# A change to a kernel

A Trainium2 kernel in raw Bass. Each change is traced through the code before it is run; then its result is given, and at the end why.

## The inputs

From the reference program:

~~~python
kernel_name = 'mk_xattn_seq_d1_seqx_r4_8f152c'
~~~

The reference program's inputs, by name, type and shape:

~~~text
x: float32 [8, 512, 256]
ctx_1024: float32 [8, 512, 256]
L0_xattn_scorer_logits: float32 [1, 512]
L0_xattn_ln1_g: float32 [256]
L0_xattn_ln1_b: float32 [256]
L0_xattn_c_attn_w: float32 [256, 768]
L0_xattn_c_attn_b: float32 [768]
L0_xattn_attn_proj_w: float32 [256, 256]
L0_xattn_attn_proj_b: float32 [256]
L0_xattn_lnx_g: float32 [256]
L0_xattn_lnx_b: float32 [256]
L0_xattn_q_attn_w: float32 [256, 256]
L0_xattn_q_attn_b: float32 [256]
L0_xattn_x_kv_w: float32 [256, 512]
L0_xattn_x_kv_b: float32 [512]
L0_xattn_x_proj_w: float32 [256, 256]
L0_xattn_x_proj_b: float32 [256]
L0_xattn_ln2_g: float32 [256]
L0_xattn_ln2_b: float32 [256]
L0_xattn_fc_w: float32 [256, 1024]
L0_xattn_fc_b: float32 [1024]
L0_xattn_mlp_proj_w: float32 [1024, 256]
L0_xattn_mlp_proj_b: float32 [256]
~~~

## The kernel

This version passes the check below. Parts that the changes do not touch are left out, as marked.

~~~python
from contextlib import ExitStack
import numpy as np
import concourse.bass as bass
from concourse import mybir
F32 = mybir.dt.float32
BF16 = mybir.dt.bfloat16
F32R = mybir.dt.float32r
ACT = mybir.ActivationFunctionType
ALU = mybir.AluOpType
AX = mybir.AxisListType
P = 128
NB, T, H = 8, 512, 256
NH = 16
HD = H // NH
INNER = 4 * H
EPS = 1e-5
SCALE = HD ** -0.5
TB = T // P
HC = H // P
FC = INNER // P
GH = 4
NG = NH // GH
HP = NH // HC
VW = HD + 1
VROW = NH * VW + (32 - VW)
STACK = 6 * HD
LAST = {"self": 0, "cross": 2}
KMAX = STACK + 3
KALL = KMAX + 2
STEP = 5
STEPS = -(-(P - 1) // STEP)
# ... lines 32 to 36 left out
PAIRS = FC // 2
GELU_CUBIC = 0.044715
TP = 2
COLS = {}
for _name, _n in (("ln1_g", HC), ("ln1_b", HC), ("lnx_g", HC), ("lnx_b", HC), ("ln2_g", HC),
                  ("ln2_b", HC), ("q1", HC), ("k1", HC), ("q2", HC), ("k2", HC), ("fc_b", FC)):
    COLS[_name] = (sum(n for _, n in COLS.values()), _n)
NCOL = sum(n for _, n in COLS.values())
# ... lines 45 to 48 left out
LEAD = GT + 6
PV_AT, ON_AT, MT_AFTER = {3: (0, 1), 5: (2, 3)}, 10, 2
RING = 3
# ... lines 52 to 64 stand in the diff
            45:dq1.0> 46:dk1.0>""",
    ("X", 0): """0:dR 2:v1.0 3:v1.1 5:tc.0 6:tc.1 7:dq1.1 7:dk1.1 18:k2.0 20:k2.1 22:R1 31:dk2.0""",
# ... lines 67 to 86 stand in the diff
          "tc": 0, "k2": 0, "ta1": 0, "dR": 0, "R1": 0, "p1": 0, "tx": 0, "q2": 0,
          "v2": -1, "R2": -1, "R3": -2, "dq2": 0, "dk2": 0,
          "ta2": -2, "p2": -2, "t2": -2, "f": -2, "u": -2, "G": -2, "y": -2, "ma": -2, "m": -2}
FIRST, END = -1, NB + 2
def planned(slot, like, i):
    beats = [[] for _ in range(BEATS)]
    for word in UNUSUAL.get((slot, like), PLAN[slot]).split():
        beat, _, names = word.partition(":")
        for name in names.split(","):
# ... lines 96 to 103 stand in the diff
def other(name):
    return name[0] + ("2" if name[1] == "1" else "1")
class Attn:
    def __init__(self, kind, like, i):
        off = 0 if kind == "self" else -1
        self.kind, self.like, self.b = kind, like + off, i + off
# ... lines 110 to 121 left out
def items(like, i):
    for slot in "XY":
        around = [attention_of(*at) for at in (beside(slot, like, i, -1), (slot, like, i), beside(slot, like, i, 1))]
        def fixed(name, position, part=None):
# ... lines 126 to 129 left out
        for beat in range(BEATS):
            for what in BEAT if (slot, like) not in EMPTY else ("plan",):
# ... lines 132 to 140 left out
                elif what == "plan":
                    for name, part, blike, b in plan[beat]:
                        yield name, part, blike, b, None, None
# ... lines 144 to 150 stand in the diff
    BEFORE[_like] = sum(n for key, n in _count.items() if "." not in key and is_dense(key))
    for _item in items(_like, _like) if _like < END else ():
        for _key in (_item[0], f"{_item[0]}.{_item[1]}"):
# ... lines 154 to 156 left out
        self.like, self.within = like, {}
# ... lines 158 to 162 left out
def ordered(like, i):
    seen = Seen(like)
# ... lines 165 to 171 left out
def block_kernel(nc, x, ctx, logits, w_qkv, w_proj1, w_q2, w_kv2, w_proj2, w_fc, w_mlp, cols, rows, out):
    with ExitStack() as stack:
        def sb(name, shape, dt=F32):
            return stack.enter_context(nc.sbuf_tensor(name, shape, dt))
        def sem(name):
            return stack.enter_context(nc.semaphore(name))
        max_scores = stack.enter_context(nc.psum_tensor("max_scores", [P, MAX_BANKS, T], F32))
        scores = stack.enter_context(nc.psum_tensor("scores", [P, EXP_BANKS, T], F32))
        pv_out = stack.enter_context(nc.psum_tensor("pv_out", [P, T], F32))
        dense = stack.enter_context(nc.psum_tensor("dense", [P, 2, T], F32))
        qkv_hi, qkv_lo = sb("qkv_hi", [P, HC, 3 * H], F32R), sb("qkv_lo", [P, HC, 3 * H], F32R)
# ... lines 183 to 187 left out
        mlp_w = sb("mlp_w", [P, FC, H])
        col = sb("col", [P, NCOL])
# ... lines 190 to 193 left out
        minus_half = sb("minus_half", [P, TB])
        x_in = sb("x_in", [P, TB, H])
        hidden1 = sb("hidden1", [P, TB, H])
        hold = sb("hold", [P, TB, H])
        hidden2 = sb("hidden2", [P, TB, H])
        normed = sb("normed", [P, TB, H])
# ... lines 200 to 220 stand in the diff
        row_max = sb("row_max", [P, 2, GH * TB])
        max_parts = sb("max_parts", [P, P], BF16)
        max_rows = sb("max_rows", [2 * GH * TB, P], BF16)
        WMAX = sum(widths("cross"))
        probs = sb("probs", [P, 2 * RING, WMAX])
# ... lines 226 to 231 stand in the diff
        mean_var = sb("mean_var", [P, TB, 2])
        var_eps = sb("var_eps", [P, TB])
        rstd = sb("rstd", [P, TB])
        mean_rstd = sb("mean_rstd", [P, TB])
# ... lines 236 to 241 stand in the diff
        ident_made = sem("ident_made")
        late_loaded = sem("late_loaded")
        bias_folded = sem("bias_folded")
        bias_added = sem("bias_added")
        qkv_hi_made = sem("qkv_hi_made")
        qkv_lo_made = sem("qkv_lo_made")
# ... lines 248 to 254 left out
        stack_loaded = {n: [sem(f"{n}_stacked_{half}") for half in range(2)] for n in ("q1", "k1", "q2", "k2")}
        max_loaded = sem("max_loaded")
        dense_made = sem("dense_made")
# ... lines 258 to 269 left out
        turned = {n: sem(f"{n}_turned") for n in ("t1", "tc", "tx", "t2", "ta1", "ta2")}
        low_turned = {n: sem(f"{n}_low_turned") for n in ("t1", "tc")}
        hi = {n: sem(f"{n}_hi") for n in stack_loaded}
        remains = {n: sem(f"{n}_rest") for n in stack_loaded}
        mid = {n: sem(f"{n}_mid") for n in stack_loaded}
        lo = {n: sem(f"{n}_lo") for n in stack_loaded}
        v_ready = {n: sem(f"{n}_ready") for n in ("v1", "v2")}
        sum_ready = {n: sem(f"{n}_sum") for n in ("p1", "p2")}
        inner_ready = sem("inner_ready")
        square_ready = sem("square_ready")
# ... lines 280 to 285 stand in the diff
        aggr_ready = {n: sem(f"aggr_{n}") for n in ("t1", "tx", "t2")}
        norm_step = {n: sem(f"norm_step_{n}") for n in ("t1", "tx", "t2")}
        norm_ready = {n: sem(f"norm_{n}") for n in ("t1", "tx", "t2")}
        gates_passed = sem("gates_passed")
        block = stack.enter_context(nc.Block())
        def wait(eng, sem_, value):
            if not (isinstance(value, int) and value <= 0):
                eng.wait_ge(sem_, value)
# ... lines 294 to 301 left out
        def released(item):
# ... lines 303 to 313 left out
            if name in v_ready:
                return v_ready[name], b * 2 + part + 1
            if name in sum_ready:
# ... lines 317 to 322 stand in the diff
        def prob_cols(kind):
            at, found = 0, []
            for k in range(TB):
                w = widths(kind)[TB - 1 - k]
                found.append((at, T - w, w))
                at += w
            return found
# ... lines 330 to 336 stand in the diff
            def load(loaded, *weights):
                for dst, src in weights:
                    sp.dma_start(dst, src.rearrange("(c p) n -> p c n", p=P)).then_inc(loaded, 16)
# ... lines 340 to 349 left out
            def rows_for_cross(n, half):
                keys, loaded = k_stack[n % 2][half], cross_rows_loaded[half]
                if n == 2:
                    sp.wait_ge(consts_dve, DVE_CONSTS)
                    for r in range(3):
                        sp.dma_start(keys[STACK + r:STACK + r + 1, :, :],
                                     key_parts[0:1, r:r + 1, :].to_broadcast([1, NH // 2, T])).then_inc(loaded, 16)
# ... lines 357 to 362 left out
            def body(like, i):
                for (name, part, blike, b, at, g), seen in ordered(like, i):
# ... lines 365 to 379 left out
                    if name in ("dq1", "dk1", "dq2", "dk2"):
# ... lines 381 to 383 left out
                        dst = (q_stack if name[0] == "q" else k_stack)[n % 2][part]
# ... lines 385 to 389 left out
                        src = parts[name[0]]
                        for p_, ready in ((0, hi), (1, mid), (2, lo)):
# ... lines 392 to 397 left out
                            for r, which in enumerate(PARTS[name[0]]):
                                if which == p_:
                                    sp.dma_start(dst[r * HD:(r + 1) * HD, :, :],
                                                 src[part * P // 2:(part + 1) * P // 2, p_].rearrange("p c t -> p (c t)")).then_inc(stack_loaded[name][part], 16)
                        if n == 1 and name == "k1" and part == 1:
                            constant_rows(1)
                    if name == "MT":
                        sp.wait_ge(max_rows_ready, at.n * NG + g + 1)
# ... lines 406 to 409 left out
                        if at.n == 1 and g == 2:
                            load(late_loaded, (proj2_w[:], w_proj2), (mlp_w[:], w_mlp))
                    if name == "m":
                        sp.wait_ge(out_ready, b * TB + part + 1)
                        sp.dma_start(out[b, part * P:(part + 1) * P, :], hidden2[:, part, :]).then_inc(out_stored, 16)
            iterations(sp, body)
            sp.wait_ge(out_stored, NB * TB * 16)
# ... lines 417 to 434 stand in the diff
                        pe.wait_ge(ready, before + t + 1)
                    last = pe.transpose(dst[:, t * P:(t + 1) * P], src[:, t, part * P:(part + 1) * P], ident[:])
                return last
            def by_feature(dst, w, at, src):
                for c in range(HC):
                    last = pe.matmul(dst, w[:, c, at:at + P], src[:, c, :], start=(c == 0), stop=(c == HC - 1))
                return last
            def split_by_feature(dst, w_hi, w_lo, at, src_hi, src_lo, low_ready, count):
                some = slice(at, at + P)
# ... lines 444 to 448 left out
                for c in range(HC):
                    last = pe.matmul(dst, w_hi[:, c, some], src_lo[:, c, :], start=False, stop=(c == HC - 1))
                return last
            def split_by_token(dst, src_hi, src_lo, w_hi, w_lo, at, t, low_ready, count):
                some, to = slice(t * P, (t + 1) * P), slice(at, at + H)
                for c in range(HC):
                    pe.matmul(dst, src_hi[:, c, some], w_hi[:, c, to], start=(c == 0), stop=False)
                    pe.matmul(dst, src_hi[:, c, some], w_lo[:, c, to], start=False, stop=False)
                pe.wait_ge(low_ready, count)
# ... lines 458 to 465 stand in the diff
            def body(like, i):
                k = 0
                recent = [x_ for x_ in items(like - 1, i - 1) if is_dense(x_[0])] if like > FIRST else []
                def claim():
                    if len(recent) >= 2:
                        wait(pe, *released(recent[-2]))
                    return (BEFORE[like] + k) % 2
                for item in items(like, i):
                    name, part, blike, b, at, g = item
                    if name == "M":
                        head, r = part // TILES, part % TILES
                        if part in (0, BEATS // 2):
                            n = "1" if at.kind == "self" else "2"
                            for of in ("q" + n, "k" + n):
                                pe.wait_ge(stack_loaded[of][part // (BEATS // 2)], (at.b + 1) * LOADS[of[0]] * 16)
# ... lines 481 to 489 left out
                        W = widths(at.kind)
                        bank = part % MAX_BANKS
                        wait(pe, max_scores_read, at.n * BEATS + part + 1 - MAX_BANKS)
                        c0 = 0
                        for q in MAX_TILES[r]:
# ... lines 495 to 499 left out
                            last = pe.matmul(max_scores[:, bank, c0 + m0:c0 + W[q]],
# ... lines 501 to 504 left out
                    elif name == "S":
# ... lines 506 to 512 left out
                        for kb in EXP_TILES[r]:
                            _, q0, w = prob_cols(at.kind)[kb]
                            last = pe.matmul(scores[:, part % EXP_BANKS, c0:c0 + w],
# ... lines 516 to 518 left out
                        last.then_inc(scores_made, 1)
                    elif name == "PV":
                        pe.wait_ge(masked, at.n * NH * 2 + (g + 1) * GH * 2 - (TB - 1 - part))
                        if part == 0:
                            if g == 0:
                                pe.wait_ge(v_ready["v1" if at.kind == "self" else "v2"], (at.b + 1) * 2)
                        c0, q0, w = prob_cols(at.kind)[part]
                        for j in range(GH):
                            head = g * GH + j
                            last = pe.matmul(pv_out[32 * j:32 * j + 32, q0:T],
                                             v_ones[at.n % 2][:, part, head * VW:head * VW + 32],
                                             probs[:, probs_slot(at, head), c0:c0 + w],
# ... lines 531 to 543 stand in the diff
                    if name == "MT":
                        pe.wait_ge(max_split, at.n * NG + g + 1)
                        last = pe.transpose(d.bitcast(BF16)[:, 0:P], max_parts[:], ident_b[:])
                    elif name == "ON":
                        pe.wait_ge(o_copied, at.n * NG + g + 1)
                        for t in range(TB):
                            last = pe.transpose(d[:, t * P:(t + 1) * P], o_turn[:, t * P:(t + 1) * P], ident[:])
                    elif name in ("t1", "tx", "t2"):
                        last = turn(d, x_in if name == "t1" else normed, part, norm_ready[name], b * TB)
                    elif name == "tc":
                        pe.wait_ge(ctx_loaded, (b + 1) * 16)
                        last = turn(d, x_in, part)
                    elif name in ("ta1", "ta2"):
# ... lines 557 to 559 left out
                        last = turn(d, attn_out, part)
                    elif name in ("q1", "k1"):
# ... lines 562 to 565 left out
                        last = split_by_feature(d, qkv_hi, qkv_lo, (name == "k1") * H + part * P, feat_a_hi, feat_a_lo,
                                                low_turned["t1"], (b + 1) * HC)
                    elif name == "q2":
                        pe.wait_ge(turned["tx"], (b + 1) * HC)
                        last = by_feature(d, q2_w, part * P, feat_b)
                    elif name == "k2":
# ... lines 572 to 574 left out
                        last = split_by_feature(d, kv2_hi, kv2_lo, part * P, feat_a_hi, feat_a_lo,
                                                low_turned["tc"], (b + 1) * HC)
                    elif name in ("v1", "v2"):
                        of = "t1" if name == "v1" else "tc"
                        pe.wait_ge(turned[of], (b + 1) * HC)
# ... lines 580 to 582 left out
                        for t in range(2):
                            last = split_by_token(d[:, t * H:(t + 1) * H], feat_a_hi, feat_a_lo, w_hi, w_lo, c0, 2 * part + t,
                                                  low_turned[of], (b + 1) * HC)
                    elif name in ("p1", "p2"):
                        if name == "p2" and part == 0 and blike == 0:
                            pe.wait_ge(late_loaded, 3 * 16)
                        pe.wait_ge(turned["ta1" if name == "p1" else "ta2"], (b + 1) * HC)
                        for t in range(2):
                            last = by_token(d[:, t * H:(t + 1) * H], feat_b,
                                            proj1_w if name == "p1" else proj2_w, 0, 2 * part + t)
# ... lines 593 to 602 stand in the diff
        @block.scalar
# ... lines 604 to 610 stand in the diff
            act.wait_ge(qkv_loaded, 16)
            for c in range(HC):
                nc.scalar.activation(qkv_hi[:, c, :], qkv_raw[:, c, :], ACT.Identity, scale=column("ln1_g", c)
                                     ).then_inc(qkv_hi_made, 1)
            def body(like, i):
                made = BEFORE[like]
                for (name, part, blike, b, at, g), seen in ordered(like, i):
                    if is_dense(name):
                        made = made + 1
                        d = dense[:, (BEFORE[like] + is_first[0]) % 2, :]
                        is_first[0] += 1
                    if name == "S":
                        head, r = part // TILES, part % TILES
# ... lines 624 to 629 stand in the diff
                            wait(act, pv_done, at.n * NG + g)
                        cols_ = prob_cols(at.kind)
                        c0, w = cols_[EXP_TILES[r][0]][0], sum(cols_[kb][2] for kb in EXP_TILES[r])
# ... lines 633 to 635 left out
                    elif name == "PV" and part == TB - 1:
                        act.wait_ge(pv_done, at.n * NG + g + 1)
                        nc.scalar.copy(o_turn[:], pv_out[:]).then_inc(o_copied, 1)
                    elif name in ("tx", "t2"):
                        ln = {"tx": "lnx", "t2": "ln2"}[name]
                        act.wait_ge(dense_made, made)
# ... lines 642 to 644 left out
                    elif name in low_turned:
                        act.wait_ge(dense_made, made)
                        nc.scalar.copy(feat_a_hi[:, part, :], d).then_inc(turned[name], 1)
                    elif name in ("ta1", "ta2"):
                        act.wait_ge(dense_made, made)
                        nc.scalar.copy(feat_b[:, part, :], d).then_inc(turned[name], 1)
                    elif name in hi:
                        if part == 0:
                            for n in "12":
                                for half in range(2):
                                    wait(act, stack_loaded[name[0] + n][half], seen(f"d{name[0]}{n}.{half}") * LOADS[name[0]] * 16)
                        if name in ("q1", "k1") and blike == 0 and part == 0:
                            act.wait_ge(bias_added, 1)
                        act.wait_ge(dense_made, made)
                        nc.scalar.activation(parts[name[0]][:, 0, part, :], d, ACT.Identity,
# ... lines 660 to 673 stand in the diff
                        act.wait_ge(cubic_ready, b * FC + 2 * part + 2)
                        nc.scalar.activation(gelu_temp[part], gelu_temp[part], ACT.Tanh,
                                             scale=GELU_CUBIC * (2 / np.pi) ** 0.5).then_inc(tanh_ready, 1)
# ... lines 677 to 682 left out
        def _(dve):
            for turn_ in range(2):
                nc.vector.memset(v_ones[turn_][:], 1.0)
            nc.vector.memset(max_parts[:], 0.0)
# ... lines 687 to 693 stand in the diff
                    lambda: nc.vector.tensor_tensor(key_rest[:, 0, :], key_bias[:], key_parts[:, 0, :], ALU.subtract),
                    lambda: nc.vector.tensor_copy(key_parts[:, 1, :], key_rest[:, 0, :]),
                    lambda: nc.vector.tensor_tensor(key_rest[:, 1, :], key_rest[:, 0, :], key_parts[:, 1, :], ALU.subtract),
                    lambda: nc.vector.tensor_copy(key_parts[:, 2, :], key_rest[:, 1, :]),
                )
                for n, step in enumerate(steps):
# ... lines 700 to 705 stand in the diff
                dve.wait_ge(kv2_split, 1)
                nc.vector.tensor_tensor(kv2_lo[:], kv2_raw, kv2_hi[:].bitcast(F32), ALU.subtract).then_inc(kv2_split, 1)
            def prepare():
                split_key_bias()
                split_kv2()
            def column(name, part):
                at = COLS[name][0] + part
# ... lines 713 to 728 stand in the diff
                wait(dve, norm_step["t2"], seen("p2.1") * 4)
                for t in range(TB):
                    last = nc.vector.bn_stats(stats[:, t, :], src[:, t, :])
                last.then_inc(stats_ready[name], 1)
                gate(dve, stats_ready[name], b + 1)
                for t in range(TB):
                    last = nc.vector.bn_aggr(mean_var[:, t, :], stats[:, t, :])
                last.then_inc(aggr_ready[name], 1)
            def body(like, i):
                made, k = BEFORE[like], 0
                for (name, part, blike, b, at, g), seen in ordered(like, i):
                    if is_dense(name):
                        made = made + 1
                        d = dense[:, (BEFORE[like] + k) % 2, :]
                        k += 1
# ... lines 744 to 749 stand in the diff
                        dve.wait_ge(max_scores_made, at.n * BEATS + part + 1)
                        c0 = 0
                        for q in MAX_TILES[r]:
                            c = j * TB + q
                            last = nc.vector.tensor_reduce(row_max[:, g % 2, c:c + 1],
# ... lines 755 to 757 left out
                        last.then_inc(max_scores_read, 1)
                        if part % GT == GT - 1:
# ... lines 760 to 763 left out
                            nc.vector.tensor_tensor(max_parts[:, n:2 * n], row_max[:, g % 2, :], max_parts[:, 0:n],
                                                    ALU.subtract).then_inc(max_split, 1)
                    elif name == "MT":
                        dve.wait_ge(dense_made, made)
                        wait(dve, max_loaded, (at.n * NG + g) * 16)
                        nc.vector.tensor_copy(max_rows[:], d.bitcast(BF16)[0:2 * GH * TB, 0:P]).then_inc(max_rows_ready, 1)
                    elif name == "ON":
                        o = d.rearrange("p (q h e) -> p q h e", q=TB, h=GH)
                        dve.wait_ge(dense_made, made)
                        nc.vector.reciprocal(recip[:, g % 2], o[:, :, :, HD]).then_inc(recip_ready, 1)
                        dve.wait_ge(recip_ready, at.n * NG + g + 1)
                        dst = attn_out[:, :, g * GH * HD:(g + 1) * GH * HD]
                        nc.vector.tensor_tensor(dst.rearrange("p q (h e) -> p q h e", h=GH), o[:, :, :, 0:HD],
                                                recip[:, g % 2].unsqueeze(3).to_broadcast([P, TB, GH, HD]),
                                                ALU.mult).then_inc(attn_ready, 1)
                    elif name in low_turned:
                        n = b * HC + part + 1
                        dve.wait_ge(turned[name], n)
                        nc.vector.tensor_tensor(feat_a_lo[:, part, :], d, feat_a_hi[:, part, :].bitcast(F32), ALU.subtract
                                                ).then_inc(low_turned[name], 1)
# ... lines 784 to 799 stand in the diff
                        for t in range(2):
                            dst = v_ones[n % 2][:, 2 * part + t, 0:NH * VW].rearrange("p (h e) -> p h e", e=VW)[:, :, 0:HD]
                            last = nc.vector.tensor_tensor(
                                dst, d[:, t * H:(t + 1) * H].rearrange("p (h e) -> p h e", e=HD),
                                bias_row(name).rearrange("p (h e) -> p h e", e=HD), ALU.add)
                        last.then_inc(v_ready[name], 1)
                    elif name in sum_ready:
                        h = hidden1 if name == "p1" else hidden2
                        dve.wait_ge(dense_made, made)
                        if part == 0:
                            dve.wait_ge(resid_ready["R1" if name == "p1" else "R2"], b + 1)
                            if name == "p2":
                                wait(dve, out_stored, seen("m") * 16)
                        hv, rv = (v[:, 2 * part:2 * part + 2, :].rearrange("p t h -> p (t h)")
                                  for v in (h, hidden1 if name == "p1" else hold))
                        nc.vector.tensor_tensor(hv, d, rv, ALU.add).then_inc(sum_ready[name], 1)
# ... lines 816 to 825 stand in the diff
                    elif name == "u":
# ... lines 827 to 837 stand in the diff
        @block.gpsimd
        def _(pool):
            nc.gpsimd.memset(ident[:], 0.0).then_inc(ident_made, 1)
# ... lines 841 to 865 left out
            def normalise(name, dst, src, b):
                gate(pool, aggr_ready[name], b + 1)
                nc.gpsimd.tensor_scalar(var_eps[:], mean_var[:, :, 1], EPS, None, ALU.add).then_inc(norm_step[name], 1)
# ... lines 869 to 871 left out
                nc.gpsimd.tensor_tensor(mean_rstd[:], mean_var[:, :, 0], rstd[:], ALU.mult).then_inc(norm_step[name], 1)
                gate(pool, norm_step[name], b * 4 + 3)
                nc.gpsimd.tensor_scalar(shift[:], mean_rstd[:], -1.0, None, ALU.mult).then_inc(norm_step[name], 1)
                gate(pool, norm_step[name], b * 4 + 4)
                for t in range(TB):
                    nc.gpsimd.tensor_scalar(dst[:, t, :], src[:, t, :], rstd[:, t:t + 1], shift[:, t:t + 1],
                                            ALU.mult, ALU.add).then_inc(norm_ready[name], 1)
            def body(like, i):
                for (name, part, blike, b, at, g), seen in ordered(like, i):
                    if name == "R2":
                        pool.wait_ge(sum_ready["p1"], (b + 1) * TP)
                        wait(pool, sum_ready["p2"], seen("p2"))
# ... lines 884 to 890 stand in the diff
                        normalise("t1", x_in, x_in, b)
                    elif name == "p1" and part == 1:
                        wait(pool, gelu_ready, seen("y"))
                        wait(pool, turned["t2"], seen("t2"))
                        normalise("tx", normed, hidden1, b)
                    elif name == "p2" and part == 1:
                        wait(pool, turned["tx"], seen("tx"))
                        normalise("t2", normed, hidden2, b)
                    elif name == "R3":
                        pool.wait_ge(norm_ready["t2"], (b + 1) * TB)
# ... lines 901 to 907 stand in the diff
                        s0 = probs_slot(at, part // TILES - 1)
                        for kb in EXP_TILES[part % TILES]:
                            c0, q0, _ = prob_cols(at.kind)[kb]
                            v = probs[:, s0:s0 + 2, c0:c0 + P]
                            nc.gpsimd.affine_select(out=v, in_=v, compare_op=ALU.is_ge, fill=0.0,
                                                    base=q0 - kb * P + LAST[at.kind], pattern=[[0, 2], [1, P]],
                                                    channel_multiplier=-1).then_inc(masked, 1)
            iterations(pool, body)
DVE_CONSTS = 7
POOL_CONSTS = 9 + 2 * STEP
IDENT = 3
def kernel(x, ctx_1024, L0_xattn_scorer_logits, L0_xattn_ln1_g, L0_xattn_ln1_b, L0_xattn_c_attn_w,
# ... lines 920 to 933 left out
    q2, q2_b = np.asarray(L0_xattn_q_attn_w), np.asarray(L0_xattn_q_attn_b)
# ... lines 935 to 951 left out
    args = [nc.dram_tensor(n, a.shape, mybir.dt.from_np(a.dtype), kind="ExternalInput").ap()
            for n, a in arrays.items()]
    args.append(nc.dram_tensor("out_y", (NB, T, H), F32, kind="ExternalOutput").ap())
    block_kernel(nc, *args)
    return run_bass_kernel_spmd(nc, [arrays], core_ids=[0]).results[0]["out_y"]
~~~

## The check

Each version is built for the chip and then run in the instruction-level simulator with its race detector on. The run must end, and the outputs must be finite and agree with the reference within bounds. A version can fail by a data race, a semaphore race, a deadlock, NaN or inf, wrong values, a read of memory that it has not written, or a refusal by the build. The simulator fills memory that was never written with NaN and refuses most reads of bytes that still belong to an earlier tile.

## Change 1, to the kernel above

~~~diff
--- before.py
+++ after.py
@@ -52,13 +52,12 @@
 BEAT = ("M", "S", "PV", "MT", "ON", "plan")
 MAX_BANKS, EXP_BANKS = 3, 2
 PLAN = {
-    "X": """7:dq2.1< 7:dk2.1< 31:dq1.0 43:dk1.0 1:L1 2:ma.3 4:m.3 8:v2.0 9:v2.1 11:t1.0 12:ta2.0 13:ta2.1 14:t1.1 15:p2.0
+    "X": """7:dq2.1< 7:dk2.1< 31:dq1.0 43:dk1.0 1:L1 8:v2.0 9:v2.1 11:t1.0 12:ta2.0 13:ta2.1 14:t1.1 15:p2.0
             17:p2.1 18:R2 19:q1.0 22:q1.1 24:k1.0 26:k1.1 26:t2.0 27:t2.1 31:f.0 33:u.0 33:f.1 35:u.1
-            35:f.2 36:G.0 38:y.0 38:u.2 38:f.3 39:R3 41:u.3 41:f.4 42:G.1 43:u.4 43:f.5 44:y.1 46:u.5
-            46:f.6 46:G.2""",
-    "Y": """7:dq1.1 7:dk1.1 31:dk2.0 43:dq2.0 0:u.6 0:y.2 0:f.7 0:dR 2:u.7 3:G.3 5:y.3 4:R1 8:v1.0 8:v1.1 11:tc.0 12:ta1.0
-            14:tc.1 14:ta1.1 16:p1.0 17:p1.1 20:k2.0 21:k2.1 22:ma.0 24:m.0 26:tx.0 27:tx.1 29:q2.0
-            32:q2.1 35:ma.1 37:m.1 43:ma.2 45:m.2""",
+            35:f.2 36:G.0 38:y.0 38:u.2 38:f.3 39:R3 41:u.3 42:G.1 44:y.1 46:ma.0 47:ma.1""",
+    "Y": """7:dq1.1 7:dk1.1 31:dk2.0 43:dq2.0 0:ma.2 0:dR 1:ma.3 3:f.4 4:R1 5:u.4 5:f.5 7:u.5 8:v1.0 8:G.2 9:v1.1 10:y.2
+            10:f.6 11:tc.0 12:ta1.0 12:u.6 13:f.7 14:tc.1 14:ta1.1 15:u.7 16:p1.0 17:p1.1 17:G.3 19:y.3 20:k2.0 21:k2.1
+            23:m.0 26:tx.0 27:tx.1 29:q2.0 32:q2.1 35:m.1 39:m.2 44:m.3""",
 }
 UNUSUAL = {
     ("Y", -1): """0:dq1.1 0:dk1.1 8:v1.0 8:v1.1 9:L1> 10:t1.0> 11:t1.1> 38:q1.0> 39:q1.1> 41:k1.0> 42:k1.1>
@@ -67,20 +66,21 @@
     ("Y", 0): "",
     ("X", 1): """0:dk2.1< 1:L1 8:v2.0 9:v2.1 10:t1.0 11:t1.1 12:ta1.0< 13:ta1.1< 14:p1.0< 15:p1.1< 18:tx.0< 19:tx.1< 20:R2 21:q2.0<
             22:q2.1< 23:dq2.0< 23:dq2.1< 25:k1.0 27:k1.1 31:dk1.0 34:q1.0 36:q1.1 43:dq1.0""",
-    ("X", NB - 1): """7:dq2.1< 7:dk2.1< 31:dk2.0 2:ma.3 4:m.3 8:v2.0 9:v2.1 12:ta2.0 13:ta2.1 15:p2.0 17:p2.1 18:R2 20:tc.0 21:tc.1
+    ("X", NB - 1): """7:dq2.1< 7:dk2.1< 31:dk2.0 8:v2.0 9:v2.1 12:ta2.0 13:ta2.1 15:p2.0 17:p2.1 18:R2 20:tc.0 21:tc.1
             23:k2.0 25:k2.1 26:t2.0 27:t2.1 31:f.0 33:u.0 33:f.1 35:u.1 35:f.2 36:G.0 38:y.0 38:u.2 38:f.3 39:R3
-            41:u.3 41:f.4 42:G.1 43:u.4 43:f.5 44:y.1 46:u.5 46:f.6 46:G.2""",
-    ("Y", NB - 1): """8:dk2.1 0:u.6 0:y.2 0:f.7 0:dR 2:u.7 3:G.3 5:y.3 4:R1 8:v2.0> 9:v2.1> 12:ta1.0 13:ta1.1 14:p1.0 15:p1.1 18:tx.0
-            19:tx.1 21:q2.0 22:q2.1 23:dq2.0 23:dq2.1 26:ma.0 28:m.0 35:ma.1 37:m.1 38:ma.2 40:m.2""",
-    ("X", NB): "0:ma.3 0:m.3",
+            41:u.3 42:G.1 44:y.1 46:ma.0 47:ma.1""",
+    ("Y", NB - 1): """8:dk2.1 0:ma.2 0:dR 1:ma.3 3:f.4 4:R1 5:u.4 5:f.5 7:u.5 8:v2.0> 8:G.2 9:v2.1> 10:y.2 10:f.6 12:ta1.0 12:u.6
+            13:ta1.1 13:f.7 14:p1.0 15:p1.1 15:u.7 17:G.3 18:tx.0 19:tx.1 19:y.3 21:q2.0 22:q2.1 23:dq2.0 23:dq2.1 26:m.0
+            28:m.1 35:m.2 38:m.3""",
+    ("X", NB): "",
     ("Y", NB): """12:ta2.0 13:ta2.1 15:p2.0 17:p2.1 18:R2 24:t2.0 25:t2.1 28:f.0 30:u.0 30:f.1 32:u.1
-            32:f.2 33:G.0 35:y.0 35:u.2 35:f.3 36:R3 38:u.3 38:f.4 39:G.1 40:u.4 40:f.5 41:y.1 43:u.5 43:f.6 43:G.2
-            45:u.6 45:y.2 45:f.7""",
-    ("X", NB + 1): """0:u.7< 0:G.3< 1:y.3< 3:ma.0< 3:m.0< 5:ma.1< 5:m.1< 8:ma.2< 8:m.2< 9:ma.3 9:m.3 12:ta2.0 12:ta2.1
-            12:p2.0 12:p2.1 12:t2.0 12:t2.1 12:f.0 12:f.1 12:u.0 12:u.1 12:f.2 12:G.0
-            12:R3 12:u.2 12:f.3 12:y.0 12:u.3 12:G.1 12:f.4 12:u.4 12:y.1 12:f.5 12:u.5 12:G.2 12:f.6
-            12:y.2 12:u.6 12:f.7 12:u.7""",
-    ("Y", NB + 1): """0:G.3 0:y.3 0:ma.0 0:m.0 0:ma.1 0:m.1 0:ma.2 0:m.2 0:ma.3 2:m.3""",
+            32:f.2 33:G.0 35:y.0 35:u.2 35:f.3 36:R3 38:u.3 39:G.1 41:y.1 42:ma.0 43:ma.1 44:ma.2 45:ma.3 46:f.4
+            47:u.4 47:f.5""",
+    ("X", NB + 1): """0:u.5< 0:f.6< 1:G.2< 2:u.6< 2:y.2< 3:f.7< 4:u.7< 5:G.3< 6:y.3< 8:m.0< 9:m.1< 10:m.2< 11:m.3<
+            12:ta2.0 12:ta2.1 12:p2.0 12:p2.1 12:t2.0 12:t2.1 12:f.0 12:f.1 12:u.0 12:u.1 12:f.2 12:G.0
+            12:R3 12:u.2 12:f.3 12:y.0 12:u.3 12:G.1 12:f.4 12:u.4 12:y.1 12:f.5 12:u.5 12:G.2 12:ma.0 12:f.6
+            12:ma.1 12:y.2 12:u.6 12:f.7 12:u.7 12:ma.2 12:G.3 12:ma.3""",
+    ("Y", NB + 1): """0:y.3 0:m.0 0:m.1 0:m.2 0:m.3""",
 }
 EMPTY = (("Y", 0), ("X", NB))
 OFFSET = {"L1": 1, "t1": 1, "q1": 1, "k1": 1, "v1": 1, "dq1": 1, "dk1": 1,
@@ -96,8 +96,6 @@
             off = {"<": -1, ">": 1}.get(name[-1], 0)
             name, _, part = name.rstrip("<>").partition(".")
             off += OFFSET[name]
-            if name in ("ma", "m") and part == "3" and slot == "X":
-                off -= 1
             if 0 <= like + off < NB:
                 beats[int(beat)].append((name, int(part or 0), like + off, i + off))
     return beats
@@ -144,7 +142,7 @@
 def probs_slot(at, head):
     return (at.n * NH // 2 + head // 2) % RING * 2 + head % 2
 def is_dense(name):
-    return name not in ("M", "S", "PV", "R1", "R2", "R3", "L1", "u", "G", "y", "ma", "dR", "dq1", "dk1", "dq2", "dk2")
+    return name not in ("M", "S", "PV", "R1", "R2", "R3", "L1", "u", "G", "y", "dR", "dq1", "dk1", "dq2", "dk2")
 STARTED, BEFORE, _count = {}, {}, {}
 for _like in range(FIRST, END + 1):
     STARTED[_like] = dict(_count)
@@ -200,21 +198,20 @@
         attn_out = sb("attn_out", [P, TB, H])
         feat_a_hi, feat_a_lo = sb("feat_a_hi", [P, HC, T], F32R), sb("feat_a_lo", [P, HC, T], F32R)
         feat_b = sb("feat_b", [P, HC, T])
-        inner = sb("inner", [P, FC, T])
-        key_bias = inner[0:1, 0, :]
-        key_rest = inner[0:1, 1:3, :]
-        key_parts = inner[0:1, 3:5, :].bitcast(BF16).rearrange("p a (b t) -> p (a b) t", t=T)
-        step_q = inner[0:STEPS, 6, :].bitcast(BF16)[:, 0:T]
-        no_bias = inner[0:3, 6, :].bitcast(BF16)[:, T:2 * T]
-        step_k = inner[0:STEPS, 7, :].bitcast(BF16)[:, 0:LAST["cross"] + T]
-        one_step_q = inner[0:STEPS, 7, :].bitcast(BF16)[:, 640:640 + P]
-        one_step_k = inner[0:STEPS, 7, :].bitcast(BF16)[:, 768:768 + P]
-        signs_both = inner[0:3, 5, :].bitcast(BF16)
+        inner = sb("inner", [P, FC // 2, T])
+        key_parts = inner[0:1, 0:2, :].bitcast(BF16).rearrange("p a (b t) -> p (a b) t", t=T)
+        step_q = inner[0:STEPS, 2, :].bitcast(BF16)[:, 0:T]
+        no_bias = inner[0:3, 2, :].bitcast(BF16)[:, T:2 * T]
+        signs_both = inner[0:3, 3, :].bitcast(BF16)
+        early = hidden2[:].rearrange("p t h -> p (t h)")
+        step_k = early[0:STEPS, 0:T].bitcast(BF16)[:, 0:LAST["cross"] + T]
+        one_step_q = early[0:STEPS, 0:T].bitcast(BF16)[:, 640:640 + P]
+        one_step_k = early[0:STEPS, 0:T].bitcast(BF16)[:, 768:768 + P]
         signs = {"minus": signs_both[:, 0:T], "plus": signs_both[:, T:2 * T]}
         parts = {s: sb(f"parts_{s}", [P, 3, HC, T], BF16) for s in "qk"}
-        rests = sb("rests", [P, HC, T])
-        rest = {"q": rests[:, 0, :], "k": rests[:, 1, :]}
-        gelu_temp = [normed[:].rearrange("p t h -> p (t h)").rearrange("p (c t) -> p c t", t=T), rests[:]] * 2
+        rest = {s: sb(f"rest_{s}", [P, HC, T]) for s in "qk"}
+        gelu_temp = [normed[:].rearrange("p t h -> p (t h)").rearrange("p (c t) -> p c t", t=T), rest["q"][:], rest["k"][:]]
+        gelu_temp.append(gelu_temp[1])
         q_stack = [[sb(f"q_stack_{k}{h}", [KSTEP, NH // 2, T], BF16) for h in range(2)] for k in range(2)]
         k_stack = [[sb(f"k_stack_{k}{h}", [KSTEP, NH // 2, T], BF16) for h in range(2)] for k in range(2)]
         v_ones = [sb(f"v_ones_{k}", [P, TB, VROW]) for k in range(2)]
@@ -226,6 +223,12 @@
         raw = probs[:].rearrange("p h w -> p (h w)")
         qkv_raw = raw[:, 0:HC * 3 * H].rearrange("p (c n) -> p c n", c=HC)
         kv2_raw = raw[:, HC * 3 * H:HC * 5 * H].rearrange("p (c n) -> p c n", c=HC)
+        key_bias = raw[0:1, HC * 5 * H:HC * 5 * H + T]
+        key_rest = raw[0:1, HC * 5 * H + T:HC * 5 * H + 3 * T].rearrange("p (c t) -> p c t", t=T)
+        inner_last = raw[:, 0:FC // 2 * T].rearrange("p (c t) -> p c t", t=T)
+        def inner_at(blike, first, n=1):
+            of = inner_last if blike == NB - 1 and first >= FC // 2 else inner
+            return of[:, first % (FC // 2):first % (FC // 2) + n, :]
         o_turn = sb("o_turn", [P, T])
         recip = sb("recip", [P, 2, TB, GH])
         stats = sb("stats", [P, TB, 6])
@@ -236,6 +239,7 @@
         shift = sb("shift", [P, TB])
         qkv_loaded = sem("qkv_loaded")
         weights_loaded = sem("weights_loaded")
+        col_loaded = sem("col_loaded")
         params_loaded = sem("params_loaded")
         consts_pool = sem("consts_pool")
         consts_dve = sem("consts_dve")
@@ -280,6 +284,7 @@
         cubic_ready = sem("cubic_ready")
         tanh_ready = sem("tanh_ready")
         gelu_ready = sem("gelu_ready")
+        half_added = sem("half_added")
         out_ready = sem("out_ready")
         resid_ready = {n: sem(f"{n}_added") for n in ("R1", "R2", "R3")}
         stats_ready = {n: sem(f"stats_{n}") for n in ("t1", "tx", "t2")}
@@ -317,6 +322,8 @@
                 return sum_ready[name], b * 2 + part + 1
             if name == "f":
                 return square_ready, b * FC + part + 1
+            if name == "ma":
+                return half_added, b * TB + part + 1
             return out_ready, b * TB + part + 1
         def mask_from(kind, q):
             return 0 if q == 0 else P * q + LAST[kind]
@@ -330,7 +337,7 @@
         @block.sync
         def _(sp):
             sp.dma_start(x_in[:], x[0].rearrange("(t p) h -> p t h", p=P)).then_inc(x_loaded, 16)
-            sp.dma_start(col[:], cols).then_inc(params_loaded, 16)
+            sp.dma_start(col[:], cols).then_inc(col_loaded, 16)
             sp.dma_start(qkv_raw, w_qkv.rearrange("(c p) n -> p c n", p=P)).then_inc(qkv_loaded, 16)
             sp.dma_start(row[:], rows.partition_broadcast(P)).then_inc(params_loaded, 16)
             sp.dma_start(key_bias[:], logits).then_inc(params_loaded, 16)
@@ -417,18 +424,21 @@
         @block.tensor
         def _(pe):
             pe.wait_ge(ident_made, IDENT)
+            pe.wait_ge(col_loaded, 16)
             pe.wait_ge(qkv_loaded, 16)
-            pe.wait_ge(params_loaded, 3 * 16)
             def ln1_b(c):
                 return col[:, COLS["ln1_b"][0] + c:COLS["ln1_b"][0] + c + 1]
             for part in range(2 * HC):
                 for c in range(HC):
-                    pe.matmul(pv_out[:, part:part + 1], qkv_raw[:, c, part * P:(part + 1) * P], ln1_b(c),
-                              start=(c == 0), stop=(c == HC - 1))
-            for c in range(HC):
-                last = pe.matmul(pv_out[:, H:2 * H], ln1_b(c).to_broadcast([P, P]), qkv_raw[:, c, 2 * H:3 * H],
-                                 start=(c == 0), stop=(c == HC - 1))
+                    last = pe.matmul(pv_out[:, part:part + 1], qkv_raw[:, c, part * P:(part + 1) * P], ln1_b(c),
+                                     start=(c == 0), stop=(c == HC - 1))
             last.then_inc(bias_folded, 1)
+            def fold_v_bias():
+                pe.wait_ge(bias_added, 1)
+                for c in range(HC):
+                    last = pe.matmul(pv_out[:, H:2 * H], ln1_b(c).to_broadcast([P, P]), qkv_raw[:, c, 2 * H:3 * H],
+                                     start=(c == 0), stop=(c == HC - 1))
+                last.then_inc(bias_folded, 1)
             def turn(dst, src, part, ready=None, before=0):
                 for t in range(TB):
                     if ready and part == 0:
@@ -458,8 +468,8 @@
                 for c in range(HC):
                     last = pe.matmul(dst, src_lo[:, c, some], w_hi[:, c, to], start=False, stop=(c == HC - 1))
                 return last
-            def by_token(dst, src, w, at, t, some=range(HC), chunks=HC):
-                for c in some:
+            def by_token(dst, src, w, at, t, chunks=HC):
+                for c in range(chunks):
                     last = pe.matmul(dst, src[:, c, t * P:(t + 1) * P], w[:, c, at:at + H],
                                      start=(c == 0), stop=(c == chunks - 1))
                 return last
@@ -531,13 +541,9 @@
                                              start=(part == 0), stop=(part == TB - 1))
                         if part == TB - 1:
                             last.then_inc(pv_done, 1)
-                    if name == "ma":
-                        bank = claim()
-                        pe.wait_ge(gelu_ready, b * PAIRS + PAIRS // 2)
-                        by_token(dense[:, bank, 0:H], inner, mlp_w, 0, part, range(FC // 2), FC)
                     if not is_dense(name):
                         continue
-                    bank = (BEFORE[like] + k) % 2 if name == "m" else claim()
+                    bank = claim()
                     recent.append(item)
                     k += 1
                     d = dense[:, bank, :]
@@ -593,10 +599,15 @@
                     elif name == "f":
                         pe.wait_ge(turned["t2"], (b + 1) * HC)
                         last = by_feature(d, fc_w, part * P, feat_b)
+                    elif name == "ma":
+                        pe.wait_ge(gelu_ready, b * PAIRS + PAIRS // 2)
+                        last = by_token(d[:, 0:H], inner, mlp_w, 0, part, FC // 2)
                     else:
                         pe.wait_ge(gelu_ready, (b + 1) * PAIRS)
-                        last = by_token(d[:, 0:H], inner, mlp_w, 0, part, range(FC // 2, FC), FC)
+                        last = by_token(d[:, 0:H], inner_at(blike, FC // 2, FC // 2), mlp_w[:, FC // 2:FC, :], 0, part, FC // 2)
                     last.then_inc(dense_made, 1)
+                    if name == "k1" and part == HC - 1 and blike == 0:
+                        fold_v_bias()
                 if like == FIRST:
                     pe.wait_ge(weights_loaded, 3 * 16)
             iterations(pe, body)
@@ -604,7 +615,7 @@
         def _(act):
             act.wait_ge(ident_made, IDENT)
             nc.scalar.activation(o_turn[:, 0:TB], minus_half[:], ACT.Exp)
-            act.wait_ge(params_loaded, 3 * 16)
+            act.wait_ge(col_loaded, 16)
             def column(name, part):
                 at = COLS[name][0] + part
                 return col[:, at:at + 1]
@@ -624,6 +635,8 @@
                         if part == 0 and at.like == 0:
                             act.wait_ge(qkv_lo_made, HC)
                             act.wait_ge(kv2_split, 2)
+                            act.wait_ge(consts_dve, DVE_CONSTS)
+                            act.wait_ge(bias_folded, 2)
                         if part % GT == 0:
                             wait(act, pv_done, at.n * NG + g - 1)
                         elif part % GT == GT // 2:
@@ -660,14 +673,14 @@
                                              bias=column(name, part)).then_inc(hi[name], 1)
                     elif name == "f":
                         act.wait_ge(dense_made, made)
-                        nc.scalar.activation(inner[:, part, :], d, ACT.Identity,
+                        nc.scalar.activation(inner_at(blike, part)[:, 0, :], d, ACT.Identity,
                                              bias=column("fc_b", part)).then_inc(inner_ready, 1)
                         pair = part // 2
                         if part % 2 == 0:
-                            wait(act, gelu_ready, b * PAIRS + max(0, pair - 1))
-                            if pair in (1, 3):
-                                for of in ("q1", "k1", "q2", "k2"):
-                                    wait(act, lo[of], seen(of))
+                            wait(act, gelu_ready, b * PAIRS + (2 if pair == 3 else 0))
+                            if pair > 0:
+                                for n in "12":
+                                    wait(act, lo["qkq"[pair - 1] + n], seen("qkq"[pair - 1] + n))
                         nc.scalar.activation(gelu_temp[pair][:, part % 2, :], d, ACT.Square,
                                              bias=column("fc_b", part)).then_inc(square_ready, 1)
                     elif name == "G":
@@ -687,7 +700,7 @@
             dve.wait_ge(ident_made, IDENT)
             nc.vector.tensor_copy(ident_b[:], ident[:]).then_inc(consts_dve, 1)
             def split_key_bias():
-                dve.wait_ge(params_loaded, 3 * 16)
+                dve.wait_ge(params_loaded, 2 * 16)
                 steps = (
                     lambda: nc.vector.tensor_scalar_mul(key_bias[:], key_bias[:], 1.0 / SCALE),
                     lambda: nc.vector.tensor_copy(key_parts[:, 0, :], key_bias[:]),
@@ -700,6 +713,16 @@
                     if n:
                         dve.wait_ge(consts_dve, n + 1)
                     step().then_inc(consts_dve, 1)
+            def split_qkv():
+                dve.wait_ge(col_loaded, 16)
+                for c in range(HC):
+                    dve.wait_ge(qkv_hi_made, c + 1)
+                    nc.vector.scalar_tensor_tensor(out=qkv_lo[:, c, :], in0=qkv_raw[:, c, :], scalar=column("ln1_g", c),
+                                                   in1=qkv_hi[:, c, :].bitcast(F32), op0=ALU.mult,
+                                                   op1=ALU.subtract).then_inc(qkv_lo_made, 1)
+                dve.wait_ge(bias_folded, 1)
+                of = slice(COLS["q1"][0], COLS["q1"][0] + 2 * HC)
+                nc.vector.tensor_tensor(col[:, of], col[:, of], pv_out[:, 0:2 * HC], ALU.add).then_inc(bias_added, 1)
             def split_kv2():
                 dve.wait_ge(weights_loaded, 3 * 16)
                 nc.vector.tensor_copy(kv2_hi[:], kv2_raw).then_inc(kv2_split, 1)
@@ -713,16 +736,6 @@
                 return col[:, at:at + 1]
             def bias_row(name):
                 return row[:, ROWS.index(name), :]
-            dve.wait_ge(params_loaded, 3 * 16)
-            for c in range(HC):
-                dve.wait_ge(qkv_hi_made, c + 1)
-                nc.vector.scalar_tensor_tensor(out=qkv_lo[:, c, :], in0=qkv_raw[:, c, :], scalar=column("ln1_g", c),
-                                               in1=qkv_hi[:, c, :].bitcast(F32), op0=ALU.mult,
-                                               op1=ALU.subtract).then_inc(qkv_lo_made, 1)
-            dve.wait_ge(bias_folded, 1)
-            of = slice(COLS["q1"][0], COLS["q1"][0] + 2 * HC)
-            nc.vector.tensor_tensor(col[:, of], col[:, of], pv_out[:, 0:2 * HC], ALU.add).then_inc(bias_added, 1)
-            nc.vector.tensor_tensor(bias_row("v1"), bias_row("v1"), pv_out[:, H:2 * H], ALU.add).then_inc(bias_added, 1)
             def statistics(name, src, b, seen):
                 wait(dve, norm_step["t1"], seen("L1") * 4)
                 wait(dve, norm_step["tx"], seen("p1.1") * 4)
@@ -744,6 +757,8 @@
                     if name == "L1":
                         dve.wait_ge(x_loaded, (b + 1) * 16)
                         statistics("t1", x_in, b, seen)
+                        if blike == 0:
+                            split_qkv()
                     elif name == "M":
                         j, r = part // TILES % GH, part % TILES
                         W = widths(at.kind)
@@ -784,16 +799,22 @@
                     elif name in hi:
                         n = b * HC + part + 1
                         if name in ("q1", "k1") and blike == 0 and part == 0:
-                            dve.wait_ge(bias_added, 2)
-                        wait(dve, lo[name], n - 1)
+                            dve.wait_ge(bias_added, 1)
+                        wait(dve, lo[name], b * HC)
                         wait(dve, lo[other(name)], seen(other(name)))
                         dve.wait_ge(hi[name], n)
-                        nc.vector.scalar_tensor_tensor(out=rest[name[0]], in0=d, scalar=column(name, part),
+                        nc.vector.scalar_tensor_tensor(out=rest[name[0]][:, part, :], in0=d, scalar=column(name, part),
                                                        in1=parts[name[0]][:, 0, part, :], op0=ALU.add,
                                                        op1=ALU.subtract).then_inc(remains[name], 1)
                         dve.wait_ge(remains[name], n)
-                        nc.vector.tensor_copy(parts[name[0]][:, 1, part, :], rest[name[0]]).then_inc(mid[name], 1)
+                        nc.vector.tensor_copy(parts[name[0]][:, 1, part, :], rest[name[0]][:, part, :]).then_inc(mid[name], 1)
                     elif name in v_ready:
+                        if name == "v1" and part == 0 and blike == 0:
+                            dve.wait_ge(params_loaded, 2 * 16)
+                            dve.wait_ge(bias_folded, 2)
+                            nc.vector.tensor_tensor(bias_row("v1"), bias_row("v1"), pv_out[:, H:2 * H], ALU.add
+                                                    ).then_inc(bias_added, 1)
+                            dve.wait_ge(bias_added, 2)
                         dve.wait_ge(dense_made, made)
                         kind = "self" if name == "v1" else "cross"
                         n = Attn(kind, blike + (kind == "cross"), b + (kind == "cross")).n
@@ -816,10 +837,16 @@
                         if part == 1:
                             dve.wait_ge(sum_ready[name], 2 * b + 2)
                             statistics("tx" if name == "p1" else "t2", h, b, seen)
-                    elif name == "m":
+                    elif name == "ma":
                         dve.wait_ge(dense_made, made)
                         if part == 0:
                             dve.wait_ge(resid_ready["R3"], b + 1)
+                        nc.vector.scalar_tensor_tensor(out=hidden2[:, part, :], in0=d[:, 0:H], scalar=0.5,
+                                                       in1=hidden2[:, part, :], op0=ALU.mult,
+                                                       op1=ALU.add).then_inc(half_added, 1)
+                    elif name == "m":
+                        dve.wait_ge(dense_made, made)
+                        dve.wait_ge(half_added, b * TB + part + 1)
                         nc.vector.scalar_tensor_tensor(out=hidden2[:, part, :], in0=d[:, 0:H], scalar=0.5,
                                                        in1=hidden2[:, part, :], op0=ALU.mult,
                                                        op1=ALU.add).then_inc(out_ready, 1)
@@ -827,11 +854,11 @@
                         dve.wait_ge(inner_ready, b * FC + part + 1)
                         dve.wait_ge(square_ready, b * FC + part + 1)
                         v = gelu_temp[part // 2][:, part % 2, :]
-                        nc.vector.scalar_tensor_tensor(out=v, in0=v, scalar=1 / GELU_CUBIC, in1=inner[:, part, :],
+                        nc.vector.scalar_tensor_tensor(out=v, in0=v, scalar=1 / GELU_CUBIC, in1=inner_at(blike, part)[:, 0, :],
                                                        op0=ALU.add, op1=ALU.mult).then_inc(cubic_ready, 1)
                     elif name == "y":
                         dve.wait_ge(tanh_ready, b * PAIRS + part + 1)
-                        v = inner[:, 2 * part:2 * part + 2, :]
+                        v = inner_at(blike, 2 * part, 2)
                         nc.vector.scalar_tensor_tensor(out=v, in0=gelu_temp[part], scalar=1.0, in1=v,
                                                        op0=ALU.add, op1=ALU.mult).then_inc(gelu_ready, 1)
             iterations(dve, body, prepare)
@@ -884,7 +911,7 @@
                         add_row(hold[:], hidden1[:], "proj2").then_inc(resid_ready["R2"], 1)
                     elif name == "R1":
                         if blike == 0:
-                            pool.wait_ge(params_loaded, 3 * 16)
+                            pool.wait_ge(params_loaded, 2 * 16)
                         pool.wait_ge(resid_loaded, (b + 1) * 16)
                         add_row(hidden1[:], hidden1[:], "proj1").then_inc(resid_ready["R1"], 1)
                     elif name == "L1":
@@ -901,7 +928,7 @@
                         add_row(hidden2[:], hidden2[:], "mlp").then_inc(resid_ready["R3"], 1)
                     elif name in lo:
                         pool.wait_ge(mid[name], b * HC + part + 1)
-                        nc.gpsimd.tensor_tensor(parts[name[0]][:, 2, part, :], rest[name[0]],
+                        nc.gpsimd.tensor_tensor(parts[name[0]][:, 2, part, :], rest[name[0]][:, part, :],
                                                 parts[name[0]][:, 1, part, :], ALU.subtract).then_inc(lo[name], 1)
                     elif name == "S" and part % (2 * TILES) >= TILES:
                         gate(pool, exp_done, at.n * BEATS + part + 1)
~~~

### Trace

1. The diff, hunk by hunk.
 - PLAN/UNUSUAL: `ma`, `m`, `f`, `u`, `G`, `y` move to new beats; the X-slot offset special case goes.
 - `is_dense`: `ma` becomes dense, with its own bank claim and `dense_made` count.
 - Buffers: `inner` halves to 4 chunks. `key_bias`, `key_rest` move to `raw` (probs); `step_k`, `one_step_*` move to `hidden2`. `rest` becomes two 2-chunk buffers. `gelu_temp` is [normed, rest q, rest k, rest q].
 - `inner_last` aliases probs for the last block's upper half.
 - Semaphores: `col_loaded` and `half_added` are added; `params_loaded` drops to 2×16.
 - PE: `fold_v_bias` moves after the first k1; `ma` and `m` become separate 4-chunk groups.
 - ACT: waits on consts and bias before the first S; new gelu waits.
 - DVE: `split_qkv` moves into L1; the v1 bias is added later; `ma` is a handler.
 - Pool: the `params_loaded` count and the `rest` slice.

2. Is the upper half of `inner` written over the lower half too early? In steady state f.0–f.3 and y.0, y.1 fill chunks 0–3, and ma.0–ma.3 read them. Then f.4 writes chunk 0 (4 % 4). In PLAN X ends at 47:ma.1; Y has 0:ma.2, 1:ma.3, 3:f.4. ACT's f.4 waits `dense_made, made`, and PE attaches the increment to f.4's last matmul, which is issued after ma.3. The tensor page states that matmuls complete in program order, so all reads of `inner` by ma.0–ma.3 are over. This closes.

3. f.5 (chunk 1), f.6 and f.7 (chunks 2, 3) also follow ma.3. Next block: f.0 at X 31 writes chunk 0, read by m.0–m.3 at Y 23, 35, 39, 44, all before f.0 on PE. `made` for f.0 covers them likewise. DVE's u.0 and y.0 reads of chunk 0 precede PE's `gelu_ready` wait in `ma`. `gelu_ready >= b*4 + 2` means y.0 and y.1 are done, as y runs 0, 1, 2, 3 on one engine. Closed.

4. Does waiting at `ma` deadlock? ma.0 sits at X46, after y.1 at X44. In ("X", NB+1) the beat-12 list has `12:G.2 12:ma.0 12:f.6`, while f.4 and f.5 come before ma.0. That is block NB-1 (offset -2), whose upper half goes to `inner_last` in probs. `inner_at` selects it because `blike == NB - 1 and first >= 4`. So f.4 does not destroy chunks 0–1.

5. Is probs free when `inner_last` is written? It covers 4·512 = 2048 columns of `raw`. f.4 for block 7 runs at like = NB+1 at beat 12. The last cross attention is b = 7. Slot X at NB and Y at NB-1 carry the attentions; EMPTY holds ("Y", 0) and ("X", NB). Cross attention of block 7 has off -1, so its slot is Y at like NB, beats 0–47, with the last group's PV trailing into the following slot, X at NB+1. The 12:ta2.0 entry follows the final ON. PE's ta2 waits on the attention output, hence on PV complete and all exp and mask before it. f.4 needs t2, p2, ta2 through `dense_made`, so ACT's write follows every probs reader. Closed.

6. `gelu_temp` sharing: pair 0 normed, pair 1 rest q, pair 2 rest k, pair 3 rest q. For f.6 ACT waits `gelu_ready >= b*4 + 2`, so y.1 has finished reading rest q. For f.0 the wait is b*4, the previous block's y.3 done. For pairs 1–3 the wait is `lo["qkq"[pair-1] + n]`: pair 1 "q", pair 2 "k", pair 3 "q". It covers Pool's read, the last reader of rest. Pair 2 needs no prior-gelu wait beyond b*4, already taken by f.0 in order.

7. The reverse: does `rest` get overwritten by DVE before gelu has read it? In Y: u.5 at 7, y.2 at 10 read rest k; y.3 at 19 reads rest q; k2.0 at 20 writes rest k and q2 at 29 writes rest q. In X, q1.0 is at 19, after y.3 of the earlier Y. y on DVE precedes on the same engine, and DVE's k2 first waits `hi[name]`, but is y.3's read complete? The hi handler waits on `lo[name]`, `lo[other]`, `hi`. A DVE instruction sequence of y.3 then a later write of rest is a write-after-read on one queue; the PSUM page says a queue is strict FIFO and the vector page that the next op starts after the pipe empties. Several DVE ops lie between. PE's claim for later dense items adds waits too. Closed.

8. normed as pair 0: PLAN t2 at X27 reads normed on PE, f.0 at 31 follows via `turned["t2"]`. Pool's tx normalisation at p1.1 (Y17) waits `gelu_ready, seen("y")`. In Y, y.3 is at beat 19, so seen at 17 counts y.2 of the block, 4b+3; y.0 is included. In the last block, no later tx. Closed.

9. Does norm t2 at p2.1 overwrite normed before y of the previous block? Except for the last block, it follows tx, which already waited. Closed.

10. `hidden2` now takes `ma` accumulation: ma adds 0.5·d after `resid_ready["R3"] >= b+1` at part 0; m waits `half_added >= b*TB+part+1`. R3 is at X39, ma.0 at X46. Parts 1–3 follow on DVE. The next p2 waits `out_stored, seen("m")*16`; m.3 at Y44 precedes p2.0 at X15. Sum: 0.5·lower plus 0.5·upper equals the earlier single group. R3's `add_row` follows `norm_ready["t2"]`, unaffected.

11. Early hidden2 aliases: `step_k`, `one_step_*` hold bytes of hidden2 columns 0–511. The first p2.0 of block 0 writes hidden2 at X like 2, beat 15. SP reads `step_k` for the constant rows at the start, including `constant_rows(1)` when `n == 1 and name == "k1" and part == 1`; n there is an attention number, n = 1 being an early one. Those reads come from setup and block 1's dk1. `dk1.0` of block 1 is at X(1) beat 31 and `7:dk1.1` follows in Y(1). DVE's p2.0 follows PV of the cross attention of block 0, in Y(1). Whether `rows_for_cross` (n = 2) or `constant_rows(1)` reads complete first rests on the `cross_rows_loaded` and `const_rows_loaded` waits: PE's M for attention n = 2 waits for the first at part 0 and at `part == BEATS//2`, and M for attention n = 1 waits for the second at part 0. M of X(2) at part 0 waits on half 0 of n=3's self stack, both halves of n=1's by then issued. The widths 640–895 of a bf16 row fit 2·512 = 1024 columns.

12. `inner` constants: `key_parts` in chunks 0–1, `step_q`, `no_bias` in chunk 2, `signs_both` in chunk 3. f.0 of block 0 first runs in X(2), beat 31. `rows_for_cross` reads `key_parts` for n == 2, the first cross attention, in Y(1), and later rows must finish before X(2) beat 31; M of cross attention n = 2 waits on the stack rows. A second cross buffer, if any other read occurs, lies in left-out lines.

13. `key_bias` at `raw` offset 2·5·256 = 2560 needs 2560+1536 = 4096 columns. probs has 6·WMAX. The cross widths with LAST = 2 are of order 512+386+258+130 = 1286 or so; 6·1286 = 7716. It fits. Exp first write to probs waits `consts_dve, DVE_CONSTS`, `kv2_split 2`, `bias_folded 2`. consts_dve: 1 for ident_b plus 6 steps = 7. That matches.

14. Can the S wait deadlock? `bias_folded` 2 comes from `fold_v_bias` after k1.1 of block 0 on PE, in ("Y", -1) at 42; S first appears at X(0). fold waits `bias_added >= 1`, from DVE's `split_qkv` in L1 (Y(-1), beat 9), which needs `qkv_hi_made` from ACT before body and `bias_folded >= 1`. In DVE, `prepare` placement is in `iterations`, left out; it needs only params 2×16 and weights. kv2_raw and qkv_raw are separate in raw. The weights load is independent of PE.

15. v1: ("Y", -1) has 8:v1.0 with OFFSET 1 → block 0. v1 at beat 8 precedes L1 at 9, but within like = -1, v1 offset 1 gives block 0 while `L1>` gives off 2-1... like + off = -1 + 1 + 1 = 1 for `L1>`, block 1. 26-beat arithmetic: X(-1) uses PLAN X, whose `1:L1` with OFFSET 1 is block 0, so L1 (`split_qkv`) comes first, k1.1 at 26, then `fold_v_bias`, then v1.0. DVE's v1 waits `bias_folded >= 2`. No cycle.

16. PSUM bank pv_out: fold's `start` clears bits in the bank, but DVE's read of columns 0–3 is complete (`bias_added >= 1`). The v1 bias read precedes `v_ready`, which PV waits on at g = 0. No conflict with PE.

17. PE claims with `ma` dense: `released` returns `half_added, b*TB+part+1`, incremented by the DVE reader of that bank. All engines count `made` by `is_dense` over the same items, so the banks agree. At beat 12 of X(NB+1), claim for ma.1 waits on ma.0's add, which DVE reaches after f.5's work and R3. No cycle appears. Space: `inner` loses 8 KiB per partition and `rest` adds 4 KiB, a net fall.

18. Weighing: the riskiest new access is `inner_last` over probs, closed by the chain PV → ON → ta2 → p2 → t2 → f.4's `dense_made`. Next is `early` in hidden2, closed by the cross stack waits, partly in left-out lines. No fault is found on the printed lines; a pass is forecast.

Verdict before the run: it passes the check (chance of passing: 80 in 100).

### Result

The version failed with a data race.

~~~text
RaceCondition: Single-core race (core 0)
READ(feat_b) without proper synchronization with prior op WRITE(feat_b) which is Activation instruction #291, but this READ is only synchronized with Activation instructions through #289.
Prior Instruction I-10493 : ACT TensorCopy wait:S[dense_made]>=113 out=[dt.float32@feat_b_set:[[1024, 128], [1, 512]]] in=[dt.float32@dense_set:[[1024, 128], [1, 512]]]  update:S[ta1_turned]++1
Current Instruction I-3404 :  PE Matmult wait:S[t2_turned]>=2 out=[dt.float32@dense_set+512:[[1024, 128], [1, 512]]] in=[dt.float32@feat_b_set:[[1024, 128], [1, 512]], dt.float32@fc_w_set+896:[[2048, 128], [1, 128]]] start_tensor_calc=True stop_tensor_calc=False tile_size=(128, 128) tile_position=(0, 0) 
~~~

## Trying a fix

The message has a PE matmult reading `feat_b` and an ACT copy, waiting for `dense_made` 113 and raising `ta1_turned`, that wrote it unordered. The read's `fc_w_set+896` is 7 * 128, so it is f.7; its wait `t2_turned` >= 2 makes it block 0's. The new PLAN "Y" puts `12:ta1.0` before `13:f.7`. ACT's ta1.0 copy replaces chunk 0 of the t2 features that `by_feature(d, fc_w, part * P, feat_b)` still needs. Before the change f.7 stood at beat 0. ("Y", NB - 1) has the same slip, with both ta1 parts ahead of f.7. A repair has to finish every f before the first ta1. A wait for ta1 would only order the read behind wrong data, so f.7 moves to beat 11 in both strings.

~~~diff
--- before.py
+++ after.py
@@ -57,5 +57,5 @@
             35:f.2 36:G.0 38:y.0 38:u.2 38:f.3 39:R3 41:u.3 42:G.1 44:y.1 46:ma.0 47:ma.1""",
     "Y": """7:dq1.1 7:dk1.1 31:dk2.0 43:dq2.0 0:ma.2 0:dR 1:ma.3 3:f.4 4:R1 5:u.4 5:f.5 7:u.5 8:v1.0 8:G.2 9:v1.1 10:y.2
-            10:f.6 11:tc.0 12:ta1.0 12:u.6 13:f.7 14:tc.1 14:ta1.1 15:u.7 16:p1.0 17:p1.1 17:G.3 19:y.3 20:k2.0 21:k2.1
+            10:f.6 11:tc.0 11:f.7 12:ta1.0 12:u.6 14:tc.1 14:ta1.1 15:u.7 16:p1.0 17:p1.1 17:G.3 19:y.3 20:k2.0 21:k2.1
             23:m.0 26:tx.0 27:tx.1 29:q2.0 32:q2.1 35:m.1 39:m.2 44:m.3""",
 }
@@ -70,6 +70,6 @@
             23:k2.0 25:k2.1 26:t2.0 27:t2.1 31:f.0 33:u.0 33:f.1 35:u.1 35:f.2 36:G.0 38:y.0 38:u.2 38:f.3 39:R3
             41:u.3 42:G.1 44:y.1 46:ma.0 47:ma.1""",
-    ("Y", NB - 1): """8:dk2.1 0:ma.2 0:dR 1:ma.3 3:f.4 4:R1 5:u.4 5:f.5 7:u.5 8:v2.0> 8:G.2 9:v2.1> 10:y.2 10:f.6 12:ta1.0 12:u.6
-            13:ta1.1 13:f.7 14:p1.0 15:p1.1 15:u.7 17:G.3 18:tx.0 19:tx.1 19:y.3 21:q2.0 22:q2.1 23:dq2.0 23:dq2.1 26:m.0
+    ("Y", NB - 1): """8:dk2.1 0:ma.2 0:dR 1:ma.3 3:f.4 4:R1 5:u.4 5:f.5 7:u.5 8:v2.0> 8:G.2 9:v2.1> 10:y.2 10:f.6 11:f.7 12:ta1.0 12:u.6
+            13:ta1.1 14:p1.0 15:p1.1 15:u.7 17:G.3 18:tx.0 19:tx.1 19:y.3 21:q2.0 22:q2.1 23:dq2.0 23:dq2.1 26:m.0
             28:m.1 35:m.2 38:m.3""",
     ("X", NB): "",
~~~

PE now issues f.7 before ta1.0, and ACT's ta1.0 copy waits for a `dense_made` count that includes f.7, so `feat_b` keeps the t2 features for all eight f parts. Chunk 3 of `inner` and `rest["q"]` are already free, since ma.3 and the wait at f.6 come earlier. No item is added or lost and every engine reads the same order. The risk left is a second fault later in the run, above all in the probs and `hidden2` aliases. Chance of passing: 80 in 100.

The patched version failed with a data race.

~~~text
RaceCondition: Single-core race (core 0)
WRITE(rest_q) without proper synchronization with prior op READ(rest_q) which is DVE instruction #1791, but this WRITE is only synchronized with DVE instructions through #1790.
Prior Instruction I-15928 : DVE TensorScalarPtr wait:S[tanh_ready]>=24 out=[dt.float32@inner_set+1024:[[2048, 128], [1, 1024]]] in=[dt.float32@rest_q_set:[[1024, 128], [1, 1024]], 1, dt.float32@inner_set+1024:[[2048, 128], [1, 1024]]] op0=AluOpType.add reverse0=False op1=AluOpType.mult reverse1=False apply_transpose=False is_tensor_scalar_addr=False is_scalar_tensor_tensor=True is_tensor_tensor_scan=False negate_second_output=False  update:S[gelu_ready]++1
[cut]
~~~

### A second try, on top of the first

The first fault is gone, and one it hid now shows. The prior op waits `tanh_ready` >= 24 and reads `rest_q` with `inner_set+1024`: y.3 of block 5, which falls in ("Y", NB - 1). The message is cut before the write. ACT's f.0 of block 6 already waits `gelu_ready` 24, so the writer is likely DVE's own remainder write for q2.0. That string has `19:y.3`, `21:q2.0` and `26:m.0`; plain "Y" has m.0 at 23 before q2.0 at 29, and PE's wait in m.0 orders y.3 through `dense_made`. Step 7 took queue order as enough. The change moved y.3 close to q2.0. The hi handler has to wait for the y's issued before it; put there, the wait serves q and k in every slot.

~~~diff
--- before.py
+++ after.py
@@ -801,4 +801,5 @@
                         if name in ("q1", "k1") and blike == 0 and part == 0:
                             dve.wait_ge(bias_added, 1)
+                        wait(dve, gelu_ready, seen("y"))
                         wait(dve, lo[name], b * HC)
                         wait(dve, lo[other(name)], seen(other(name)))
~~~

Pool already waits `gelu_ready` with `seen("y")`, so the count has the right unit. On DVE it names only y increments issued earlier on the same queue, so it cannot deadlock, and at q2.0 of ("Y", NB - 1) it reaches 24. Later increments are ordered after the wait. The risk is a further fault in the tail, in `inner_last` over probs or in the last block's tight order at beat 12, which no run has yet reached. Chance of passing: 82 in 100.

The patched version passed the check.

The run confirms the two moves and the DVE wait together in the simulator; the patched version was not run on a chip. It supports a DVE writer, which the second try gave only as likely, and the body of `seen` is left out. Neither race is reported any more. The wait is wider than needed: k2.0 after `19:y.3` also waits for y.3, though it writes `rest["k"]`. Putting y.3 back ahead of p1.1 would be another repair to try; no run shown tests it.

## Why change 1 failed

A shared buffer may be refilled only after its last reader. Before the change `0:f.7` stood ahead of `12:ta1.0`, so the copy's `dense_made` count included f.7, and the Trainium skill's tensor page has matmuls complete in program order. On a chip the early refill can do harm too: nothing holds f.7 and the copy apart, so f.7 may multiply attention features.

The second rule is that the check orders a DVE write after an earlier DVE read only through a wait or an explicit drain. Before the change `5:y.3` preceded p1.1. Pool's wait on `seen("y")` there covered it, and that order reached DVE's q2.0 through the tx normalisation, `turned["tx"]` and `dense_made`. With y.3 at 19, after p1.1, the count left it out. In plain "Y" m.0 still supplied the order; in ("Y", NB - 1) m.0 comes after q2.0. No run shows whether a chip is harmed there.

The trace in hindsight. Steps 2 and 3 took f.4 to f.7 only as writers of `inner`, with "f.5 (chunk 1), f.6 and f.7 (chunks 2, 3) also follow ma.3". No step asked what the moved f reads. `feat_b` appears in none of the 18 steps, although f, p1, p2 and q2 read it.

Step 7 had the second pair in hand, y.3 at 19 and a later write of `rest["q"]`, and closed it with "the next op starts after the pipe empties" from the vector page. That page adds that a next op which is not held starts earlier. The other ground, "PE's claim for later dense items adds waits too", names no wait that counts y.3, and the step looked at plain "Y" but not at ("Y", NB - 1). Step 8 saw that the wait at p1.1 stops at y.2, but did not ask what else that wait had ordered.

Step 14 put block 0's L1 and k1.1 in ("Y", -1). Those entries carry `>`, so they are block 1; step 15 corrected L1 and used X's k1.1. Step 11 makes the same kind of slip: with OFFSET 1, `31:dk1.0` in X(1) and `7:dk1.1` in Y(1) are block 2, while block 1's are `46:dk1.0>` in ("Y", -1) and `7:dk1.1` in ("X", 0). Step 5 lets slot X at NB carry an attention, though `EMPTY` holds ("X", NB) and only plan entries run there.

To carry over. When a schedule change moves an item past other entries, list every buffer the moved item reads as well as writes, and check that no refill of a shared buffer now falls between that buffer's fill and the moved read. Then, in every variant of the schedule, find the wait that counts the moved read before the next write, on the same engine too.
